# A change to a kernel

A Trainium2 kernel in raw Bass. Each change is traced through the code before it is run; then its result is given, and at the end why.

## The inputs

From the reference program:

~~~python
kernel_name = 'mk_gnn_preln_d4_gnn_r8_56a604'
~~~

The reference program's inputs, by name, type and shape:

~~~text
x: float32 [384, 512]
src: int32 [12672]
dst: int32 [12672]
edge_attr_128: float32 [12672, 128]
edge_type_2: int32 [12672]
L0_gnn_Wq: float32 [512, 512]
L0_gnn_Wk: float32 [512, 512]
L0_gnn_Wv: float32 [512, 512]
L0_gnn_bq: float32 [512]
L0_gnn_bk: float32 [512]
L0_gnn_bv: float32 [512]
L1_gnn_basis1: float32 [30, 512, 512]
L1_gnn_att1: float32 [2, 30]
L1_gnn_gate_w1: float32 [2, 512, 1]
L1_gnn_root1: float32 [512, 512]
L1_gnn_bias1: float32 [512]
L1_gnn_basis2: float32 [30, 512, 512]
L1_gnn_att2: float32 [2, 30]
L1_gnn_gate_w2: float32 [2, 512, 1]
L1_gnn_root2: float32 [512, 512]
L1_gnn_bias2: float32 [512]
L2_gnn_W1: float32 [512, 1024]
L2_gnn_att_src1: float32 [8, 128]
L2_gnn_att_dst1: float32 [8, 128]
L2_gnn_b1: float32 [1024]
L2_gnn_W2: float32 [1024, 512]
L2_gnn_att_src2: float32 [8, 64]
L2_gnn_att_dst2: float32 [8, 64]
L2_gnn_b2: float32 [512]
L3_gnn_W1: float32 [512, 640]
L3_gnn_b1: float32 [512]
L3_gnn_W2: float32 [512, 512]
L3_gnn_b2: float32 [512]
L3_gnn_W_ih: float32 [1536, 512]
L3_gnn_W_hh: float32 [1536, 512]
L3_gnn_b_ih: float32 [1536]
L3_gnn_b_hh: float32 [1536]
L3_gnn_gamma: float32 [512]
L3_gnn_beta: float32 [512]
L3_gnn_run_mean: float32 [512]
L3_gnn_run_var: float32 [512]
~~~

## The kernel

This version passes the check below. Parts that the changes do not touch are left out, as marked.

~~~python
from contextlib import ExitStack
import concourse.bass as bass
import concourse.mybir as mybir
from concourse.alu_op_type import AluOpType as ALU
ACT = mybir.ActivationFunctionType
AX_X = mybir.AxisListType.X
F32 = mybir.dt.float32
F32R = mybir.dt.float32r
BF16 = mybir.dt.bfloat16
F16 = mybir.dt.float16
I32 = mybir.dt.int32
P = 128
N = 384
NT = N // P
F = 512
FC = F // P
E = 12672
ET = E // P
ED = 128
HEADS = 8
D0 = F // HEADS
BASES = 30
REL = 2
LN_EPS = 1e-5
BN_EPS = 1e-5
SLOPE = 0.2
FAR = -1e30
C1, C2 = 128, 64
HALF = F // 2
SLOT = 2048
GR = 64
PJ = BASES // 2
PM = 3
TB = PJ // PM
PB = HALF // GR * TB
PS, DS = 4, 4
DB = BASES // 2
EB = 3
SR, VR = 6, 8
NB = 6
BW = N // NB
SLACK = 400
KEY = 1024
LB = 9
WIN = 128
LW = 27
STEP = 105
PAD = 12
LAG = 3
EA = 6
XR, AHEAD = 6, 3
LC = 3
LU = 6
def blocks_of(t):
    per = E // NB
    return [m for m in range(NB) if P * t - SLACK < per * (m + 1) and P * (t + 1) + SLACK > per * m]
VISITS = [(t, m) for t in range(ET) for m in blocks_of(t)]
FIRST = [min(v for v, (t, b) in enumerate(VISITS) if b == m) for m in range(NB)]
LAST = [max(v for v, (t, b) in enumerate(VISITS) if b == m) for m in range(NB)]
PLAIN = [sum(1 for u in range(v + 1) if u not in LAST) for v in range(len(VISITS))]
UPTO = [max(v for v, (u, b) in enumerate(VISITS) if u == t) + 1 for t in range(ET)]
def build(nc, a, out):
    with ExitStack() as ctx:
        def sb(name, shape, dt=F32):
            return ctx.enter_context(nc.sbuf_tensor(name, shape, dt))
        def sem(name):
            return ctx.enter_context(nc.semaphore(name))
        ps = ctx.enter_context(nc.psum_tensor("ps", [P, 8, 512], F32))
        mixm = sb("mixm", [P, 26624])
        ring_d = mixm[:, 0:DS * SLOT].rearrange("p (k n) -> p k n", k=DS)
        ring_p = mixm[:, DS * SLOT:DS * SLOT + PS * PM * F].rearrange("p (k n) -> p k n", k=PS)
        spread = mixm[:, 18432:18432 + 2 * PJ * REL * GR].rearrange("p (l j r n) -> p l j r n", l=2, j=PJ, r=REL)
        w_mix = [mixm[:, o:o + 4096] for o in (14336, 22528)]
        def w_rows(l, r, c):
            return w_mix[l][:, (r * FC + c) * F:(r * FC + c + 1) * F]
        with nc.sbuf_tensor("node_head", [P, 7168], F32), nc.sbuf_tensor("gxr", [P, 2, NT, F], F32R) as gxr:
            gx_hi, gx_lo = gxr[:, 0], gxr[:, 1]
        node = sb("node", [P, 10752])
# ... lines 79 to 89 left out
        h = sb("h", [P, NT, F])
        hT = sb("hT", [P, FC, N])
        att = h[:, :, 0:N]
        rows = sb("rows", [P, 3, F])
# ... lines 94 to 121 left out
        gate = sb("gate", [P, NT, REL])
        ga_w = [mixm[:, 18432:22528].rearrange("p (c n) -> p c n", c=FC),
                mixm[:, 0:4096].rearrange("p (c n) -> p c n", c=2 * FC)]
        ga_wT = [mixm[:, 14336:18432].rearrange("p (j n) -> p j n", j=HEADS),
                 mixm[:, 4096:8192].rearrange("p (j n) -> p j n", j=FC)]
        ga_b = mixm[:, 8192:9728]
        C = [C1, C2]
        hx = [node[:, 0:NT * HEADS * (c + 1)].rearrange("p (t h n) -> p t h n", t=NT, h=HEADS) for c in C]
        o_ga = [node[:, 3096:6168].rearrange("p (t n) -> p t n", t=NT),
                node[:, 1560:3096].rearrange("p (t n) -> p t n", t=NT)]
        oT = node[:, 6168:9240].rearrange("p (c n) -> p c n", c=2 * FC)
        far = node[:, 9240:10392].rearrange("p (t n) -> p t n", t=NT)
        wa = [sb("wa0", [P, FC, 40]), sb("wa1", [P, 2 * FC, 40])]
        ga_a1 = sb("ga_a1", [P, FC, 40])
        waT = [mixm[0:40, 13696:14208], mixm[0:40, 14336:15360]]
        aT = mixm[0:40, 13696:14080]
        pick = sb("pick", [48, HEADS], F32R)
        pick2 = sb("pick2", [48, 2, HEADS])
        acols = sb("acols", [P, NT, 40])
        rfull = sb("rfull", [P, NT, 2, HEADS])
        rcols = sb("rcols", [P, NT, 2, 32], F32R)
        far_max = sb("far_max", [P, NT, HEADS])
        far_m = sb("far_m", [P, NT, HEADS])
        as02 = sb("as02", [P, NT, HEADS])
        den = sb("den", [P, 2, NT])
        rec = sb("rec", [P, 2, NT])
        lsum = sb("lsum", [P, NT])
        lmax = sb("lmax", [P, NT])
        w_hh = mixm[:, 18432:24576].rearrange("p (c n) -> p c n", c=FC)
        w1a = mixm[:, 24576:26624].rearrange("p (c n) -> p c n", c=FC)
        w_ih = mixm[:, 10240:16384].rearrange("p (c n) -> p c n", c=FC)
        w2 = mixm[:, 16384:18432].rearrange("p (c n) -> p c n", c=FC)
        w1b = sb("w1b", [P, F])
        b_hh = rows[:].rearrange("p a n -> p (a n)")
        b_ih = mixm[:, 8192:9728]
        b1 = mixm[:, 9728:10240]
        agg = mixm[:, 0:1536].rearrange("p (t n) -> p t n", t=NT)
        aggT = mixm[:, 1536:3072].rearrange("p (c n) -> p c n", c=FC)
        ls_exp = mixm[:, 4096:5632].rearrange("p (t n) -> p t n", t=NT)
        mT = mixm[:, 4096:5632].rearrange("p (c n) -> p c n", c=FC)
        bn_rows = mixm[:, 5632:6656].rearrange("p (a n) -> p a n", a=2)
        gh = node[:, 0:4608].rearrange("p (t n) -> p t n", t=NT)
        got = [node[:, 4608:9216].rearrange("p (q n) -> p q n", q=LB),
               mixm[:, 18432:23040].rearrange("p (q n) -> p q n", q=LB)]
        ea = [node[:, 9216:10368].rearrange("p (m n) -> p m n", m=LB // LC),
              mixm[:, 24576:25728].rearrange("p (m n) -> p m n", m=LB // LC)]
        tmp = node[:, 4608:9216].rearrange("p (q n) -> p q n", q=LB)
        pre = [mixm[:, o:o + F] for o in (1536, 2048, 2560, 3584, 6656, 7168)]
        idx = sb("idx", [P, ET], I32)
        bn = sb("bn", [P, 5, FC])
# ... lines 172 to 175 left out
        with nc.sbuf_tensor("early", [P, 1472], F32) as early:
# ... lines 177 to 185 left out
        with nc.sbuf_tensor("mats", [P, 4, NT, N], F32) as mats:
            cnt, cntT = mats[:, 0], mats[:, 1]
        with nc.sbuf_tensor("mats_head", [P, 2, NT, N], F32), nc.sbuf_tensor("counts", [P, 2, NT, N], F32R) as counts:
# ... lines 189 to 192 left out
        ex = [mats[:, 1 + k] for k in range(3)]
        ex += [mixm[:, 10240 + k * NT * N:10240 + (k + 1) * NT * N].rearrange("p (t n) -> p t n", t=NT)
               for k in range(XR - 3)]
        zs = mixm[:, 3072:3584]
        sq = [at.rearrange("p (e n) -> p e n", e=3) for at in (mixm[:, 7680:8064], node[:, 10368:10752])]
        oh_w = oh_r[:].rearrange("p k (e n) -> p k e n", e=3)
        nodes_dram = nc.dram_tensor("nodes_scratch", (N, F), F32, kind="Internal").ap()
# ... lines 200 to 292 left out
        ls_max = sem("ls_max")
# ... lines 294 to 296 left out
        bn_ok = sem("bn_ok")
# ... lines 298 to 301 left out
        gh_mm = sem("gh_mm")
        gh_ok = sem("gh_ok")
# ... lines 304 to 326 left out
        bank = [ps[:, b, :] for b in range(8)]
        def bank3(b, w):
            return bank[b][:, 0:NT * w].rearrange("p (t n) -> p t n", t=NT)
        def cols(t):
            return slice(t * P, (t + 1) * P)
        YB = [5, 0, 4, 5, 0, 4, 5, 0]
        OB = [1, 2, 3]
        HX = [(0, 0, 1), (1, 0, 2), (2, 0, 3), (0, 1, 2), (1, 1, 3), (2, 1, 2)]
        HX_AS = [[2, 1, 2, 1, 2, 1, 2, 1], [3] * HEADS]
        HX_PV = [[4, 4, 4], [4, 4]]
# ... lines 337 to 341 left out
        HB = [[0, 4, 5, 1] if s == 2 else [0, 1, 2, 3] for s in range(5)]
        GB = [2, 3, 1, 2, 3, 1, 2, 3, 1]
        NB3 = [7, 0, 1]
        HALVES = [slice(0, HALF), slice(HALF, F)]
        GK = [(2 + k) % 8 for k in range(12)]
        GI = {(t, e): 3 * t + e + 1 + (e == 2 and t == NT - 1) for t in range(NT) for e in range(3)}
        GP = [(t, c) for t in range(NT) for c in (HALVES if t == NT - 1 else [slice(0, F)])]
        block = ctx.enter_context(nc.Block())
        @block.sync
        def _(sp):
# ... lines 352 to 354 left out
            def load_p(b):
                if b >= PS:
                    sp.wait_ge(p_used, b - PS + 1)
                sp.dma_start(ring_p[:, b % PS, :], a["basis_p"][b]).then_inc(ld_p[b % PS], 16)
# ... lines 359 to 390 left out
            sp.wait_ge(hx_mm, 2 * NT)
            sp.dma_start(w_hh, a["w_hh"]).then_inc(ld_l3, 16)
            sp.dma_start(w2, a["w2"]).then_inc(ld_ih, 16)
            def edges(i):
                e = i % 2
                for m in range(LB // LC):
                    if i >= 2:
                        sp.wait_ge(sum_ok, (i - 2) * LB + LC * m + LC)
                    at = i * (LB // LC) + m
                    sp.dma_start(ea[e][:, m:m + 1, :], a["edge_attr"][:, at:at + 1, :]).then_inc(ld_ea[e][m], 16)
# ... lines 401 to 416 left out
        def _(pool):
            nc.gpsimd.iota(iota32[:], [[1, N]], base=0, channel_multiplier=0,
                           allow_small_or_imprecise_dtypes=True)
            nc.gpsimd.iota(keys, [[KEY, 2], [1, N]], base=0, channel_multiplier=0,
                           allow_small_or_imprecise_dtypes=True)
            for f, end in ((lo_f, 0), (hi_f, 1)):
                t = 0
                while t < ET:
                    edge = min(blocks_of(t)) if end == 0 else max(blocks_of(t)) + 1
                    u = t
                    while u < ET and edge == (min(blocks_of(u)) if end == 0 else max(blocks_of(u)) + 1):
                        u += 1
                    nc.gpsimd.memset(f[:, t:u], float(BW * edge))
                    t = u
            for w in range(0, ET, LW):
                nc.gpsimd.memset(start_f[:, w:min(w + LW, ET)], float(STEP * (w // LW) - PAD))
            nc.gpsimd.iota(pidx[:], [[0, 1]], base=0, channel_multiplier=1,
                           allow_small_or_imprecise_dtypes=True).then_inc(consts, 1)
            def load_d(k):
                if k >= DS:
                    pool.wait_ge(mix_done, 4 * (k - DS) + 4)
                pool.dma_start(ring_d[:, k % DS, :], a["basis_d"][k]).then_inc(ld_d[k % DS], 16)
            def spread_out(l):
                for j in range(PJ):
                    for r in range(REL):
                        ins = nc.gpsimd.tensor_scalar(spread[:, l, j, r, :], place[:], pairc[:, l, j, r:r + 1], None,
                                                      ALU.mult)
                    if j % PM == PM - 1:
                        ins.then_inc(sp_ok, 1)
            pool.wait_ge(ld_sp, 16)
            pool.wait_ge(place_ok, 1)
            spread_out(0)
            pool.wait_ge(ld_x, 16)
            pool.dma_start(rows[:, 0], a["rows"][0].partition_broadcast(P)).then_inc(ld_row0, 16)
            pool.dma_start(mixc[:], a["mixc"].partition_broadcast(P)).then_inc(ld_mixc, 16)
            pool.wait_ge(ld_l0, 32)
            for k in range(DS):
                load_d(k)
            spread_out(1)
            for k in range(DS, 2 * DB):
                load_d(k)
            for n in range(2 * HEADS):
                pool.wait_ge(exg_ok, n + 1)
                hd = n % HEADS
                nc.gpsimd.tensor_tensor(ex[hd % XR], ex[hd % XR], cnt, ALU.mult).then_inc(pg_ok, 1)
            pool.wait_ge(pn_st, 16)
            def gathers(i):
                e = i % 2
                for q in range(LB):
                    if i >= 2:
                        pool.wait_ge(lo_ok, (i - 2) * LB + q + 1)
                    nc.gpsimd.indirect_dma_start(
                        out=got[e][:, q, :], out_offset=None, in_=nodes_dram,
                        in_offset=bass.IndirectOffsetOnAxis(ap=idx[:, i * LB + q:i * LB + q + 1], axis=0)
                    ).then_inc(ld_got[e][q // LC], 16)
            pool.wait_ge(ld_idx, 16)
            gathers(0)
            pool.wait_ge(gh_mm, NT * 3)
            for i in range(1, ET // LB):
                gathers(i)
        @block.scalar
        def _(act):
            def ln_act(s, before=None):
                act.wait_ge(ln_var, s + 1)
                nc.scalar.activation(lnv[:], ve[:], ACT.Ln).then_inc(s_step, 1)
                act.wait_ge(s_step, (s if before is None else before) + 1)
                nc.scalar.activation(y0[:], lnv[:], ACT.Exp, scale=-0.5).then_inc(ln_y, 1)
                act.wait_ge(ln_scale, s + 1)
                for t in (0, 2):
                    nc.scalar.activation(h[:, t, :], x[:, t, :], ACT.Relu, bias=nbias[:, t:t + 1],
                                         scale=rstd[:, t:t + 1]).then_inc(h_ok, 1)
            def hT_act(s):
                for c in (1, 3):
                    act.wait_ge(hT_mm, FC * s + c + 1)
                    nc.scalar.copy(hT[:, c, :], bank[HB[s][c]][:, 0:N]).then_inc(hT_s, 1)
            def rows_out(n):
                act.wait_ge(p_used, TB * (n + 1))
                l, q = divmod(n, HALF // 64)
                for r in range(REL):
                    to = w_rows(l, r, q // 2)[64 * (q % 2):64 * (q % 2) + 64, :]
                    nc.scalar.copy(to, bank[6 + n % 2][64 * r:64 * r + 64, :]).then_inc(w_cp, 1)
# ... lines 498 to 520 left out
            def block_out(m):
                act.wait_ge(blk_mm, m + 1)
                half = slice(BW * (m % 2), BW * (m % 2) + BW)
                for e, cT in enumerate((c1T, c0T)):
                    nc.scalar.copy(cT[half, m // 2, :], bank[4 + m % 2][BW * e:BW * (e + 1), 0:N]).then_inc(blk_cp, 1)
# ... lines 526 to 553 left out
            def attention_act(g):
# ... lines 555 to 559 left out
                def hx_out(n):
                    t, part, b = HX[n]
                    act.wait_ge(hx_mm, 2 * NT * g + n + 1)
                    nc.scalar.copy(hx[g][:, t, part * heads:(part + 1) * heads, 0:nh],
                                   bank[b][:, 0:heads * nh].rearrange("p (h n) -> p h n", h=heads)).then_inc(hx_ok, 1)
# ... lines 565 to 569 left out
                def low(hd):
                    n = g * HEADS + hd
                    act.wait_ge(rb_mm, 2 * n + 2)
                    if g or hd >= XR:
                        act.wait_ge(pv_mm, g * HEADS + max(hd - XR + 1, 0))
                    for t in range(NT):
                        nc.scalar.activation(ex[hd % XR][:, t, :], bank[6 + hd % 2][:, 0:N], ACT.Identity,
                                             bias=as02[:, t, hd:hd + 1]).then_inc(low_ok, 1)
                low(0)
                low(1)
                for hd in range(HEADS):
                    act.wait_ge(lr_ok, g * HEADS + hd + 1)
                    nc.scalar.activation(ex[hd % XR], ex[hd % XR], ACT.Exp).then_inc(exg_ok, 1)
                    if g == 0 and hd < NT:
                        hx_out(NT + hd)
                    if g == 1 and hd in (0, 3):
                        hx_out(NT + 1 + hd // 3)
                    if hd + 2 < HEADS:
                        low(hd + 2)
            def staged(n, b):
                act.wait_ge(av_mm, n + 1)
                nc.scalar.copy((waT[0], waT[1][:, 0:F], waT[1][:, F:2 * F])[n], bank[b][0:40, :]).then_inc(av_ok, 1)
            def folded(g, b):
                act.wait_ge(wa_mm, g + 1)
                kc = FC * (g + 1)
                nc.scalar.copy(wa[g][:], bank[b][:, 0:kc * 40].rearrange("p (c n) -> p c n", c=kc)).then_inc(wa_ok, 1)
# ... lines 596 to 612 left out
            for e in range(2):
                act.wait_ge(bnr_mm, e + 1)
                nc.scalar.copy(bn_rows[:, e, :], bank[(7, 0)[e]]).then_inc(bn_ok, 1)
            ln_act(3, 4)
            hT_act(4)
# ... lines 618 to 624 left out
            def window_out(w):
                act.wait_ge(scat, min((w + 1) * LW, ET))
                if w:
                    act.wait_ge(z_used, w)
                nc.scalar.copy(zs, bank[7][:, :]).then_inc(z_ok, 1)
            def square(t):
                k = t // 3
                if k >= 2:
                    act.wait_ge(ow_ok, k - 1)
                nc.scalar.activation(sq[k % 2][:, t % 3, :], iota32[:, 0:WIN], ACT.Square,
                                     bias=dstw_f[:, t:t + 1], scale=-1.0).then_inc(sq_ok, 1)
            def marks(k):
                act.wait_ge(sq_ok, 3 * k + 3)
                if k >= 3:
                    act.wait_ge(scat, 3 * (k - 2))
                nc.scalar.activation(oh_w[:, k % 3], sq[k % 2], ACT.Relu, bias=ones[:, 0:1], scale=-1.0
                                     ).then_inc(ow_ok, 1)
            def upper(base, e, q, first):
                act.wait_ge(sum_ok, base + (q + 1))
                if not (first and q < 3):
                    act.wait_ge(scat, base + (q - 2))
                nc.scalar.activation(m_hi[:, q % 3, :], got[e][:, q, :], ACT.Relu).then_inc(hi_ok, 1)
            def upper_all():
                for q in range(LB):
                    upper(0, 0, q, True)
                with act.Fori(0, ET // LB // 2) as j:
                    for e in (1, 0):
                        for q in range(LB):
                            upper(j * (2 * LB) + (2 - e) * LB, e, q, False)
# ... lines 654 to 676 left out
            def update_gate(t):
                act.wait_ge(gz_v, t + 1)
                nc.scalar.activation(gz[:, t % 2], gz[:, t % 2], ACT.Sigmoid).then_inc(gz_s, 1)
            def reset_gate(n):
                t, c = GP[n]
                act.wait_ge(gr_v, n + 1)
                nc.scalar.activation(gr[:, t % 2, c], gr[:, t % 2, c], ACT.Sigmoid).then_inc(gr_s, 1)
            def candidate(n):
                t, c = GP[n]
                act.wait_ge(gn_v, n + 1)
                nc.scalar.activation(gn[:, t % 2, c], gn[:, t % 2, c], ACT.Tanh).then_inc(gn_s, 1)
# ... lines 688 to 696 left out
        def _(dve):
            steps = [0]
            def link(ins):
                steps[0] += 1
                ins.then_inc(v_step, 1)
                dve.wait_ge(v_step, steps[0])
            def ln_vec(s, fill=(), ready=None):
                for t in range(NT):
                    if ready is not None:
                        ready(t)
                    ins = nc.vector.bn_stats(stats[:, t, :], x[:, t, :])
                link(ins)
                for t in range(NT):
                    ins = nc.vector.bn_aggr(mv[:, t, :], stats[:, t, :])
                ln_rest(s, ins, fill)
# ... lines 712 to 726 left out
            def hT_vec(s):
                for c in (0, 2):
                    dve.wait_ge(hT_mm, FC * s + c + 1)
                    nc.vector.tensor_copy(hT[:, c, :], bank[HB[s][c]][:, 0:N]).then_inc(hT_v, 1)
            flat = mixc[:].rearrange("p l b r -> p (l b) r")
            def mix(u):
# ... lines 733 to 758 left out
            def gated(l, r):
                for t in range(NT):
                    dve.wait_ge(gx_hi_ok, NT * (REL * l + r) + t + 1)
                    nc.vector.scalar_tensor_tensor(out=gx_lo[:, t, :], in0=h[:, t, :], scalar=gate[:, t, r:r + 1],
                                                   in1=gx_hi[:, t, :].bitcast(F32), op0=ALU.mult,
                                                   op1=ALU.subtract).then_inc(gx_ok, 1)
# ... lines 765 to 802 left out
            dve.wait_ge(hT_s, 2)
            nc.vector.reduce_sum(hsum[:], hT[:], AX_X).then_inc(hsum_ok, 1)
            def make_s(k, at):
                nc.vector.tensor_scalar(oh_s[:, k, :], keys[:, 0, :], src_f[:, at], None, ALU.is_equal)
            def make_d(k, m, at):
                nc.vector.tensor_scalar(oh_d[:, k], keys[:, :, BW * m:BW * (m + 1)], v_f[:, at], None,
                                        ALU.is_equal).then_inc(oh_ok, 1)
            def visited(v):
                if v in LAST:
                    dve.wait_ge(blk_mm, LAST.index(v) + 1)
                else:
                    dve.wait_ge(oh_used, PLAIN[v])
# ... lines 815 to 835 left out
            def both_types(k):
                dve.wait_ge(blk_cp, 4 * (k + 1))
                nc.vector.tensor_tensor(cntT[:, k, :], c0T[:, k, :].bitcast(F32),
                                        c1T[:, k, :].bitcast(F32), ALU.add).then_inc(cntT_ok, 1)
# ... lines 840 to 911 left out
            def add_second(t):
                dve.wait_ge(rg_mm, NT + t + 1)
                nc.vector.tensor_tensor(x[:, t, :], x[:, t, :], bank[OB[t]], ALU.add).then_inc(x2_ok, 1)
                dve.wait_ge(x2_ok, t + 1)
# ... lines 916 to 919 left out
            def attention_vec(g):
# ... lines 921 to 951 left out
                def leaky(hd):
                    n = done + hd
                    dve.wait_ge(rb_mm, 2 * n + 1)
                    for t in range(NT):
                        dve.wait_ge(low_ok, NT * n + t + 1)
                        ins = nc.vector.scalar_tensor_tensor(
                            out=ex[hd % XR][:, t, :], in0=bank[4 + hd % 2][:, 0:N], scalar=acols[:, t, hd:hd + 1],
                            in1=ex[hd % XR][:, t, :], op0=ALU.add, op1=ALU.max)
                    ins.then_inc(lr_ok, 1)
# ... lines 961 to 973 left out
                def residual(k):
                    at = slice(2 * C2 * k, 2 * C2 * (k + 1))
                    dve.wait_ge(pv_used, HEADS + 2 * k + 2)
                    link(nc.vector.tensor_tensor(x[:, :, at], x[:, :, at], o_ga[1][:, :, at], ALU.add))
                    for t in range(NT):
                        ins = nc.vector.bn_stats(part_stats[:, t, k, :], x[:, t, at])
                    return ins
                for hd in range(AHEAD):
                    leaky(hd)
                for hd in range(HEADS):
                    if hd + AHEAD < HEADS:
                        leaky(hd + AHEAD)
                    normalise(hd)
                    if g == 1 and hd in (5, 6, 7):
                        for k in {5: (0, 1), 6: (2,), 7: (3,)}[hd]:
                            ins = residual(k)
# ... lines 990 to 1002 left out
            link(nc.vector.tensor_tensor(bn_y1[:], bn_s[:, 0, :], bn[:, 2, :], ALU.mult))
            nc.vector.tensor_tensor(bn_s[:, 1, :], bn[:, 1, :], bn_y1[:], ALU.subtract).then_inc(bn_ok, 1)
            link(attention_vec(1))
            for t in range(NT):
# ... lines 1007 to 1011 left out
            def edge_sum(base, n, e, q):
                if q % LC == 0:
                    dve.wait_ge(ld_got[e][q // LC], n * LC)
                dve.wait_ge(pre_mm, base + (q + 1 - EA))
                nc.vector.tensor_tensor(got[e][:, q, :], got[e][:, q, :], bank[4 + q % 3], ALU.add).then_inc(sum_ok, 1)
            def early_sum(q):
                if q % LC == 0:
                    dve.wait_ge(ld_got[0][q // LC], 16 * LC)
                dve.wait_ge(early_ok, q + 1)
                nc.vector.tensor_tensor(got[0][:, q, :], got[0][:, q, :], pre[q], ALU.add).then_inc(sum_ok, 1)
            def lower(base, e, q):
                dve.wait_ge(hi_ok, base + (q + 1))
                nc.vector.scalar_tensor_tensor(out=m_lo[:, q % 3, :], in0=got[e if q >= 0 else 1 - e][:, q % LB, :],
                                               scalar=0.0, in1=m_hi[:, q % 3, :].bitcast(F32), op0=ALU.max,
                                               op1=ALU.subtract).then_inc(lo_ok, 1)
            def messages(base, n, e, first, width):
                for q in range(LB):
                    if not first:
                        edge_sum(base, n, e, q)
                    if width == WIN and not (first and q < 4):
                        dve.wait_ge(scat, base + (q - 3))
                    if width == N:
                        if not (first and q < 3):
                            dve.wait_ge(scat, base + (q - 2))
                        nc.vector.tensor_scalar(oh_r[:, q % 3, :], iota32[:], dst_f[:, bass.ds(base + q, 1)], None,
                                                ALU.is_equal)
                    if q >= first:
                        lower(base, e, q - 1)
            def nodes(early):
                dve.wait_ge(ld_l3, 80)
                for t in range(NT):
                    dve.wait_ge(pn_mm, t + 1)
                    nc.vector.tensor_tensor(agg[:, t, :], bank[NB3[t]], b1, ALU.add).then_inc(pn_ok, 1)
                dve.wait_ge(ld_b3, 16)
                link(nc.vector.tensor_tensor(b_hh[:, 0:2 * F], b_hh[:, 0:2 * F], b_ih[:, 0:2 * F], ALU.add))
                for n in range(NT * 3):
                    t, gate_ = divmod(n, 3)
                    if n == 1:
                        for j in range(NT):
                            ins = nc.vector.tensor_tensor(x[:, j, :], x[:, j, :], h[:, j, :], ALU.add)
                        link(ins)
                    if n == 2:
                        dve.wait_ge(bn_ok, 3)
                        for j in range(NT):
                            ins = nc.vector.tensor_tensor(h[:, j, :], h[:, j, :], bn_rows[:, 0, :], ALU.mult)
                        link(ins)
                    if n == 3:
                        dve.wait_ge(ls_sum, 1)
                        link(nc.vector.tensor_tensor(lsum[:], smax[:], lsum[:], ALU.add))
                        for j in range(NT):
                            ins = nc.vector.tensor_scalar(x[:, j, :], x[:, j, :], lsum[:, j:j + 1], None, ALU.subtract)
                        link(ins)
                    if n == 4:
                        for j in range(NT):
                            ins = nc.vector.tensor_tensor(x[:, j, :], x[:, j, :], bn_rows[:, 1, :], ALU.add)
                        link(ins)
                    if n in (5, 6):
                        for q in range(3 * n - 15, 3 * n - 12):
                            early_sum(q)
                    if n == 7:
                        for q in range(EA, LB):
                            edge_sum(0, 16, 0, q)
                    if n == NT * 3 - 1:
                        for q in range(early):
                            lower(0, 0, q)
                    dve.wait_ge(gh_mm, n + 1)
                    nc.vector.tensor_tensor(gh[:, t, gate_ * F:(gate_ + 1) * F], bank[GB[n]],
                                            b_hh[:, gate_ * F:(gate_ + 1) * F], ALU.add).then_inc(gh_ok, 1)
            at_branch = steps[0]
            with dve.If(strays > 0):
                nodes(0)
                messages(0, 16, 0, 1, N)
                with dve.Fori(0, ET // LB // 2) as j:
                    for e in (1, 0):
                        messages(j * (2 * LB) + (2 - e) * LB, j * 16 + 16 * (2 - e), e, 0, N)
            steps[0] = at_branch
            with dve.Else():
                nodes(2)
                for i in range(ET // LB):
# ... lines 1091 to 1100 left out
            def update_sum(t):
                dve.wait_ge(gi_mm, GI[t, 0])
                nc.vector.tensor_tensor(gz[:, t % 2], bank[GK[GI[t, 0]]], gh[:, t, F:2 * F], ALU.add).then_inc(gz_v, 1)
            def reset_sum(n):
                t, c = GP[n]
                dve.wait_ge(gi_mm, GI[t, 1] + n - t)
                nc.vector.tensor_tensor(gr[:, t % 2, c], bank[GK[GI[t, 1] + n - t]][:, c], gh[:, t, c], ALU.add).then_inc(gr_v, 1)
            def update_used(t):
                dve.wait_ge(gz_s, t + 1)
                link(nc.vector.tensor_tensor(gd[:, t % 2], gz[:, t % 2], h[:, t, :], ALU.mult))
                nc.vector.tensor_tensor(x[:, t, :], x[:, t, :], gd[:, t % 2], ALU.add)
                return nc.vector.scalar_tensor_tensor(out=gz[:, t % 2], in0=gz[:, t % 2], scalar=1.0,
                                                      in1=bn_rows[:, 0, :], op0=ALU.subtract, op1=ALU.mult)
            def reset_used(n):
                t, c = GP[n]
                dve.wait_ge(gr_s, n + 1)
                link(nc.vector.tensor_tensor(gr[:, t % 2, c], gr[:, t % 2, c], gh[:, t, 2 * F:3 * F][:, c], ALU.mult))
                return nc.vector.tensor_tensor(gr[:, t % 2, c], gr[:, t % 2, c], b_ih[:, 2 * F:3 * F][:, c], ALU.add)
            def candidate_sum(n):
                t, c = GP[n]
                dve.wait_ge(gi_mm, GI[t, 2] + n - t)
                nc.vector.tensor_tensor(gn[:, t % 2, c], bank[GK[GI[t, 2] + n - t]][:, c], gr[:, t % 2, c], ALU.add
                                        ).then_inc(gn_v, 1)
            def blend(n):
                t, c = GP[n]
                dve.wait_ge(gn_s, n + 1)
                link(nc.vector.tensor_tensor(gn[:, t % 2, c], gn[:, t % 2, c], gz[:, t % 2, c], ALU.mult))
                nc.vector.tensor_tensor(x[:, t, c], x[:, t, c], gn[:, t % 2, c], ALU.subtract).then_inc(out_ok, 1)
# ... lines 1129 to 1146 left out
        def _(pe):
            def chain(o, pairs, first=True, last=True):
                for n, (l, r) in enumerate(pairs):
                    ins = nc.tensor.matmul(o, l, r, start=first and n == 0, stop=last and n == len(pairs) - 1)
                return ins
            def transpose_h(s, ready):
                for t in range(NT):
                    ready(t)
                    for c in range(FC):
                        ins = nc.tensor.transpose(bank[HB[s][c]][:, cols(t)], h[:, t, cols(c)], ident[:])
                        if t == NT - 1:
                            ins.then_inc(hT_mm, 1)
            def normalised(s):
                def ready(t):
                    if t == 1:
                        pe.wait_ge(h_v, s + 1)
                    else:
                        pe.wait_ge(h_ok, 2 * s + 1 + t // 2)
                return ready
            folds = [(0, 0, j, 4) for j in range(HEADS)] + [(1, half, j, 6 + half) for half in range(2) for j in range(FC)]
            def attention_vectors(count):
                for g, half, j, b in folds[:count]:
                    if j == 0:
                        pe.wait_ge(ld_gaT[g], 16)
                        pe.wait_ge(ld_gaa, 48)
                    ins = nc.tensor.matmul(bank[b][0:40, :], ga_a[g][:, j, :], ga_wT[g][:, j, half * F:(half + 1) * F],
                                           start=j == 0, stop=j == HEADS // (g + 1) - 1)
                    if j == HEADS // (g + 1) - 1:
                        ins.then_inc(av_mm, 1)
                del folds[:count]
            def fold(g, b):
                pe.wait_ge(av_ok, 2 * g + 1)
                for c in range(FC * (g + 1)):
                    ins = nc.tensor.transpose(bank[b][:, 40 * c:40 * (c + 1)], waT[g][:, cols(c)], ident[0:40, 0:40])
                ins.then_inc(wa_mm, 1)
            def mix_rows(b):
                n = b // TB
                if b % PB < TB:
                    pe.wait_ge(sp_ok, b // PB * TB + b % TB + 1)
                if b % TB == 0 and n >= 2:
                    pe.wait_ge(w_cp, REL * (n - 1))
                pe.wait_ge(ld_p[b % PS], 16 * (b // PS + 1))
                for m in range(PM):
                    j = b % TB * PM + m
                    ins = nc.tensor.matmul(bank[6 + n % 2], spread[:, b // PB, j].rearrange("p r n -> p (r n)"),
                                           ring_p[:, b % PS, m * F:(m + 1) * F], start=j == 0, stop=j == PJ - 1)
                ins.then_inc(p_used, 1)
# ... lines 1194 to 1200 left out
                def from_root(t):
                    chain(bank[OB[t]], [(hT[:, c, cols(t)], roots[:, l, c, :]) for c in range(FC)], last=False)
# ... lines 1203 to 1220 left out
                def products(c, last=False):
                    for t in range(NT):
                        ins = chain(bank[OB[t]], [(yT[:, r * FC + c, cols(t)], w_rows(l, r, c)) for r in range(REL)],
                                    first=False, last=last)
                        if last:
                            ins.then_inc(rg_mm, 1)
# ... lines 1227 to 1244 left out
            pe.wait_ge(ld_l0, 32)
            chain(bank[0][:, 0:N], [(wqkv[:, c, 0:2 * D0], hT[:, c, :]) for c in range(FC)]).then_inc(l0_mm, 1)
            def values():
                for t in range(NT):
                    ins = chain(bank3(2, D0)[:, t, :], [(hT[:, c, cols(t)], wqkv[:, c, 2 * D0:3 * D0])
                                                        for c in range(FC)])
                ins.then_inc(l0_mm, 1)
            def mean_value():
                pe.wait_ge(hsum_ok, 1)
                pe.wait_ge(ld_wvm, 16)
                chain(bank[3][:, 0:F - D0], [(hsum[:, c:c + 1].to_broadcast([P, P]), wvm[:, c, :])
                                             for c in range(FC)]).then_inc(l0_mm, 1)
            def zeros(banks, first):
                for b in banks:
                    ins = nc.tensor.matmul(bank[b], zero[:, 0:1].to_broadcast([P, P]),
                                           zero[:, 0:1].to_broadcast([P, 512]), start=first, stop=not first)
                return ins
            def count(s, k, m, first, last):
                for_s, for_d = oh_s[:, s, :], oh_d[:, k].rearrange("p e n -> p (e n)")
                return nc.tensor.matmul(bank[4 + m % 2][:, 0:N], for_d, for_s, start=first, stop=last)
# ... lines 1265 to 1295 left out
            for k in range(NT):
# ... lines 1297 to 1301 left out
                pe.wait_ge(blk_cp, (4, 10, 12)[k])
                nc.tensor.matmul(bank[3 + k][:, 0:N], qT[:, cols(k)], kT, start=True, stop=True).then_inc(sc_mm, 1)
            mix_rows(12)
            mix_rows(13)
# ... lines 1306 to 1315 left out
            ins.then_inc(o7_mm, 1)
            chain(bank[5][:, 0:N], [(ones[:], cnt[:, t, :]) for t in range(NT)]).then_inc(deg_mm, 1)
            for b in range(15, 18):
                mix_rows(b)
# ... lines 1320 to 1328 left out
            def attention(g):
                nh, kc, inT = C[g], FC * (g + 1), (oT if g else hT)
                done = g * HEADS
                pe.wait_ge(wa_ok, g + 1)
                chain(bank[4][0:40, 0:N], [(wa[g][:, c, :], inT[:, c, :]) for c in range(kc)]).then_inc(aT_mm, 1)
                if g == 0:
                    attention_vectors(1)
# ... lines 1336 to 1346 left out
                def project(count):
                    for n, c in steps[:count]:
                        t, part, b = HX[n]
                        if n >= NT and c == 0:
                            pe.wait_ge(hx_ok, 2 * NT * g + n - 1)
                        ins = nc.tensor.matmul(bank[b][:, 0:w], inT[:, c, cols(t)],
                                               ga_w[g][:, c, part * w:(part + 1) * w],
                                               start=c == 0, stop=c == kc - 1)
                        if c == kc - 1:
                            ins.then_inc(hx_mm, 1)
                    del steps[:count]
# ... lines 1358 to 1370 left out
                for t in range(NT):
                    ins = nc.tensor.transpose(bank[4][0:64, cols(t)],
                                              rcols[:, t].rearrange("p e n -> p (e n)").bitcast(F32), ident[:])
                ins.then_inc(rT_mm, 1)
                pe.wait_ge(rT_ok, g + 1)
                def row_terms(hd):
                    n = done + hd
                    if hd >= 2:
                        pe.wait_ge(lr_ok, n - 1)
                    for e in range(2):
                        both = slice(32 * e, 32 * e + 2 * HEADS)
                        if n < 2 and e == 1:
                            pe.wait_ge(av_ok, n + 2)
                        nc.tensor.matmul(bank[4 + 2 * e + hd % 2][:, 0:N],
                                         pick[both, hd:hd + 1].to_broadcast([2 * HEADS, P]),
                                         rT[both, :], start=True, stop=True).then_inc(rb_mm, 1)
# ... lines 1387 to 1391 left out
                for hd in range(HEADS):
# ... lines 1393 to 1405 left out
                    for j in range(NT):
                        ins = chain(o[:, j, :], [(ex[hd % XR][:, t, cols(j)], hx[g][:, t, hd, :])
                                                 for t in range(NT)])
                    ins.then_inc(pv_mm, 1)
                    if g == 1 and HEADS // 2 <= hd < HEADS // 2 + EA // 2:
                        for q in range(2 * hd - HEADS, 2 * hd - HEADS + 2):
                            if q % LC == 0:
                                pe.wait_ge(ld_ea[0][q // LC], 16)
                            if q >= 2:
                                pe.wait_ge(early_ok, q - 1)
                            nc.tensor.matmul(bank[2 + q % 2], ea[0][:, q // LC, cols(q % LC)], w1b[:], start=True,
                                             stop=True).then_inc(early_mm, 1)
            transpose_h(3, normalised(2))
# ... lines 1419 to 1425 left out
            for c in range(2 * FC):
                if c == 2 * FC - 1:
                    pe.wait_ge(wa_ok, 2)
                for t in range(NT):
                    ins = nc.tensor.transpose(bank[c][:, cols(t)], o_ga[0][:, t, cols(c)], ident[:])
                ins.then_inc(oT_mm, 1)
            pe.wait_ge(oT_v, FC)
            pe.wait_ge(oT_s, FC)
            pe.wait_ge(set_ok, 2)
            attention(1)
            pe.wait_ge(bn_ok, 1)
            for e in range(2):
                if e:
                    pe.wait_ge(pv_used, 2 * HEADS - 1)
                for c in range(FC):
                    ins = nc.tensor.matmul(bank[(7, 0)[e]][:, cols(c)], bn_s[:, e, c:c + 1].to_broadcast([P, P]),
                                           ident[:], start=True, stop=True)
                ins.then_inc(bnr_mm, 1)
            def edge_part(base, n, e, q, first):
                if q % LC == 0:
                    pe.wait_ge(ld_ea[e][q // LC], n)
                if not first:
                    pe.wait_ge(sum_ok, base + (q - 2))
                nc.tensor.matmul(bank[4 + q % 3], ea[e][:, q // LC, cols(q % LC)], w1b[:], start=True, stop=True
                                 ).then_inc(pre_mm, 1)
            for q in range(EA, LB):
                edge_part(0, 16, 0, q, True)
            pe.wait_ge(bn_ok, 3)
            transpose_h(4, normalised(3))
            pe.wait_ge(hT_v, 2 * 5)
            pe.wait_ge(hT_s, 2 * 5)
            pe.wait_ge(ld_l3, 80)
            for t in range(NT):
                chain(bank[NB3[t]], [(hT[:, c, cols(t)], w1a[:, c, :]) for c in range(FC)]).then_inc(pn_mm, 1)
            for n in range(NT * 3):
                t, gate_ = divmod(n, 3)
                if n == 2:
                    pe.wait_ge(pn_ok, NT)
                if n >= 3:
                    pe.wait_ge(gh_ok, n - 2)
                chain(bank[GB[n]], [(hT[:, c, cols(t)], w_hh[:, c, gate_ * F:(gate_ + 1) * F])
                                    for c in range(FC)]).then_inc(gh_mm, 1)
            def scatter_all(base, q):
                pe.wait_ge(lo_ok, base + (q + 1))
                for c in range(FC):
                    for m in (m_hi, m_lo):
                        ins = nc.tensor.matmul(bank[c][:, PAD:PAD + N], m[:, q % 3, cols(c)], oh_r[:, q % 3, :],
                                               start=False, stop=False)
                ins.then_inc(scat, 1)
            def scatter(t):
                if t and t % LW == 0:
                    pe.wait_ge(z_ok, t // LW)
                if t % 3 == 0:
                    pe.wait_ge(ow_ok, t // 3 + 1)
                pe.wait_ge(lo_ok, t + 1)
                for m in (m_hi, m_lo):
                    ins = nc.tensor.matmul(bank[7], oh_w[:, t // 3 % 3, t % 3, :], m[:, t % 3, :],
                                           start=m is m_hi and t % LW == 0,
                                           stop=m is m_lo and (t % LW == LW - 1 or t == ET - 1))
                ins.then_inc(scat, 1)
            def sums_all():
                for q in range(LAG, LB):
                    scatter_all(0, q - LAG)
                with pe.Fori(0, ET // LB // 2) as j:
                    for e in (1, 0):
                        for q in range(LB):
                            edge_part(j * (2 * LB) + (2 - e) * LB, j * 16 + 16 * (2 - e), e, q, False)
                            scatter_all(j * (2 * LB) + (2 - e) * LB, q - LAG)
                for q in range(LB - LAG, LB):
                    scatter_all(ET - LB, q)
            def sums_windows():
                def add_window(w):
                    pe.wait_ge(z_ok, w + 1)
                    final = w == (ET - 1) // LW
                    for c in range(FC):
                        ins = nc.tensor.matmul(bank[c][:, w * STEP:w * STEP + WIN], zs[:, cols(c)], ident[:],
                                               start=False, stop=final)
                        if final:
                            ins.then_inc(sums_ok, 1)
                    if not final:
                        ins.then_inc(z_used, 1)
                for t in range(LAG, ET):
                    if t >= LB:
                        edge_part(t - t % LB, t // LB // 2 * 16 + 16, t // LB % 2, t % LB, False)
                    scatter(t - LAG)
                    if t > LW and t % LW == 7:
                        add_window(t // LW - 1)
                for t in range(ET - LAG, ET):
# ... lines 1514 to 1526 left out
            for c in range(FC):
                for k in range(FC):
                    if c == 0:
                        pe.wait_ge((aggT_v, aggT_s)[k % 2], k // 2 + 1)
                    ins = nc.tensor.matmul(bank[4 + c][:, 0:N], w2[:, k, cols(c)], aggT[:, k, :], start=k == 0,
                                           stop=k == FC - 1)
                ins.then_inc(mT_mm, 1)
            def gate_sum(k, t, e, cs):
                at = (F, 0, 2 * F)[e]
                if k > 8:
                    pe.wait_ge((gz_v, gr_v, gn_v)[k - 9], 1)
                for c in range(FC):
                    if k == 1:
                        pe.wait_ge(mT_ok, c + 1)
                    ins = nc.tensor.matmul(bank[GK[k]][:, cs], mT[:, c, cols(t)],
                                           w_ih[:, c, at + cs.start:at + cs.stop], start=c == 0, stop=c == FC - 1)
                ins.then_inc(gi_mm, 1)
# ... lines 1544 to 1549 left out
def kernel(**inputs):
    import numpy as np
    import concourse.bacc as bacc
    from concourse.bass_utils import run_bass_kernel_spmd
    def get(name):
        return np.asarray(inputs[name])
    def chunks(w):
        return w.reshape(-1, P, w.shape[1]).transpose(1, 0, 2)
    def by_rows(basis):
        return basis.reshape(TB, PM, 2, HALF // GR, GR, F).transpose(3, 0, 2, 4, 1, 5).reshape(PB, P, PM * F)
    def by_pairs(basis):
        return basis.reshape(DB, 2, 2, P, F).transpose(0, 3, 1, 2, 4).reshape(DB, P, SLOT)
    basis = [get("L1_gnn_basis1"), get("L1_gnn_basis2")]
    att = np.stack([get("L1_gnn_att1"), get("L1_gnn_att2")]).reshape(2, REL, PJ, 2)
    fold_in = np.zeros((P, HEADS + FC, 40), np.float32)
    for e, n in enumerate(("src", "dst")):
        one, two = get(f"L2_gnn_att_{n}1"), get(f"L2_gnn_att_{n}2")
        for hd in range(HEADS):
            fold_in[:, hd, 32 * e + hd] = one[hd]
            fold_in[C2 * (hd % 2):C2 * (hd % 2) + C2, HEADS + hd // 2, 32 * e + hd] = two[hd]
    lay = {
        "x": chunks(get("x")),
        "edge": np.stack([get(n).reshape(ET, P).T for n in ("src", "dst", "edge_type_2")], axis=1),
        "wqkv": chunks(np.concatenate([get(f"L0_gnn_W{n}")[:, F - D0:] for n in "qkv"], axis=1)),
        "bqk": np.concatenate([get("L0_gnn_bq")[F - D0:], get("L0_gnn_bk")[F - D0:]])[:, None],
        "wvm": chunks(get("L0_gnn_Wv")[:, :F - D0]),
        "rows": np.stack([get("L0_gnn_bv"), get("L1_gnn_bias1"), get("L1_gnn_bias2")]),
        "mixc": np.stack([get("L1_gnn_att1").T, get("L1_gnn_att2").T]),
        "gw": np.stack([get(f"L1_gnn_gate_w{l}")[:, :, 0].reshape(REL, FC, P).transpose(2, 1, 0) for l in (1, 2)], axis=1),
        "roots": np.stack([chunks(get("L1_gnn_root1")), chunks(get("L1_gnn_root2"))], axis=1),
        "pairc": np.repeat(att.transpose(3, 0, 2, 1), GR, axis=0),
        "basis_p": np.concatenate([by_rows(b[:, :HALF]) for b in basis]),
        "basis_d": np.concatenate([by_pairs(b[:, HALF:]) for b in basis]),
        "ga_w1": chunks(get("L2_gnn_W1")),
        "ga_w1T": chunks(get("L2_gnn_W1").T),
        "ga_w2": chunks(get("L2_gnn_W2")),
        "ga_w2T": chunks(get("L2_gnn_W2").T),
        "ga_a": fold_in,
        "ga_b": np.concatenate([get("L2_gnn_b1"), get("L2_gnn_b2")]),
        "edge_attr": get("edge_attr_128").T.reshape(ED, ET // LC, LC * P),
        "w1a": chunks(get("L3_gnn_W1").T[:F]),
        "w1b": get("L3_gnn_W1").T[F:],
        "b1": get("L3_gnn_b1"),
        "w2": chunks(get("L3_gnn_W2").T),
        "w_ih": chunks(get("L3_gnn_W_ih").T),
        "w_hh": chunks(get("L3_gnn_W_hh").T),
        "b_ih": get("L3_gnn_b_ih"),
        "b_hh": get("L3_gnn_b_hh"),
        "bn": np.stack([get(f"L3_gnn_{n}").reshape(FC, P).T for n in ("gamma", "beta", "run_mean", "run_var", "b2")], axis=1),
    }
    nc = bacc.Bacc("TRN2", target_bir_lowering=False, num_devices=1)
    arrays, aps = {}, {}
    for name, v in lay.items():
        v = np.ascontiguousarray(v)
        arrays[f"{name}_dram"] = v
        aps[name] = nc.dram_tensor(f"{name}_dram", v.shape, mybir.dt.from_np(v.dtype), kind="ExternalInput").ap()
    out = nc.dram_tensor("out_dram", (N, F), F32, kind="ExternalOutput").ap()
    build(nc, aps, out.rearrange("(t p) n -> p t n", p=P))
    r = run_bass_kernel_spmd(nc, [arrays], core_ids=[0])
    return r.results[0]["out_dram"]
~~~

## The check

Each version is built for the chip and then run in the instruction-level simulator with its race detector on. The run must end, and the outputs must be finite and agree with the reference within bounds. A version can fail by a data race, a semaphore race, a deadlock, NaN or inf, wrong values, a read of memory that it has not written, or a refusal by the build. The simulator fills memory that was never written with NaN and refuses most reads of bytes that still belong to an earlier tile.

## Change 1, to the kernel above

~~~diff
--- before.py
+++ after.py
@@ -147,7 +147,7 @@
         rec = sb("rec", [P, 2, NT])
         lsum = sb("lsum", [P, NT])
         lmax = sb("lmax", [P, NT])
-        w_hh = mixm[:, 18432:24576].rearrange("p (c n) -> p c n", c=FC)
+        w_hh = mixm[:, 18432:24576].rearrange("p (g c n) -> p g c n", g=3, c=FC)
         w1a = mixm[:, 24576:26624].rearrange("p (c n) -> p c n", c=FC)
         w_ih = mixm[:, 10240:16384].rearrange("p (c n) -> p c n", c=FC)
         w2 = mixm[:, 16384:18432].rearrange("p (c n) -> p c n", c=FC)
@@ -463,6 +463,8 @@
             def gathers(i):
                 e = i % 2
                 for q in range(LB):
+                    if i == 1 and q % FC == 0:
+                        pool.wait_ge(gh_mm, NT * (q // FC + 1))
                     if i >= 2:
                         pool.wait_ge(lo_ok, (i - 2) * LB + q + 1)
                     nc.gpsimd.indirect_dma_start(
@@ -470,9 +472,7 @@
                         in_offset=bass.IndirectOffsetOnAxis(ap=idx[:, i * LB + q:i * LB + q + 1], axis=0)
                     ).then_inc(ld_got[e][q // LC], 16)
             pool.wait_ge(ld_idx, 16)
-            gathers(0)
-            pool.wait_ge(gh_mm, NT * 3)
-            for i in range(1, ET // LB):
+            for i in range(ET // LB):
                 gathers(i)
         @block.scalar
         def _(act):
@@ -1045,7 +1045,7 @@
                 dve.wait_ge(ld_b3, 16)
                 link(nc.vector.tensor_tensor(b_hh[:, 0:2 * F], b_hh[:, 0:2 * F], b_ih[:, 0:2 * F], ALU.add))
                 for n in range(NT * 3):
-                    t, gate_ = divmod(n, 3)
+                    gate_, t = divmod(n, NT)
                     if n == 1:
                         for j in range(NT):
                             ins = nc.vector.tensor_tensor(x[:, j, :], x[:, j, :], h[:, j, :], ALU.add)
@@ -1458,12 +1458,12 @@
             for t in range(NT):
                 chain(bank[NB3[t]], [(hT[:, c, cols(t)], w1a[:, c, :]) for c in range(FC)]).then_inc(pn_mm, 1)
             for n in range(NT * 3):
-                t, gate_ = divmod(n, 3)
+                gate_, t = divmod(n, NT)
                 if n == 2:
                     pe.wait_ge(pn_ok, NT)
                 if n >= 3:
                     pe.wait_ge(gh_ok, n - 2)
-                chain(bank[GB[n]], [(hT[:, c, cols(t)], w_hh[:, c, gate_ * F:(gate_ + 1) * F])
+                chain(bank[GB[n]], [(hT[:, c, cols(t)], w_hh[:, gate_, c, :])
                                     for c in range(FC)]).then_inc(gh_mm, 1)
             def scatter_all(base, q):
                 pe.wait_ge(lo_ok, base + (q + 1))
@@ -1592,7 +1592,7 @@
         "b1": get("L3_gnn_b1"),
         "w2": chunks(get("L3_gnn_W2").T),
         "w_ih": chunks(get("L3_gnn_W_ih").T),
-        "w_hh": chunks(get("L3_gnn_W_hh").T),
+        "w_hh": chunks(get("L3_gnn_W_hh").T).reshape(P, FC, 3, F).transpose(0, 2, 1, 3),
         "b_ih": get("L3_gnn_b_ih"),
         "b_hh": get("L3_gnn_b_hh"),
         "bn": np.stack([get(f"L3_gnn_{n}").reshape(FC, P).T for n in ("gamma", "beta", "run_mean", "run_var", "b2")], axis=1),
~~~

### Trace

1. Hunks in order.
 - `w_hh` keeps mixm 18432:24576 but is viewed as `[P, 3, 4, 512]` (gate, chunk, column).
 - `gathers(i)` gains, for i == 1 and q in {0, 4, 8}, a wait on `gh_mm` of `NT * (q // FC + 1)`. It writes `got[e]` and increments `ld_got`.
 - The separate `gathers(0)` and the wait `gh_mm >= NT * 3` are removed. One loop covers i = 0..10.
 - `nodes` on DVE: `gate_, t = divmod(n, NT)`. This touches `gh`, `b_hh` and `bank[GB[n]]`.
 - PE: the same divmod, with rhs `w_hh[:, gate_, c, :]`.
 - Host: the `w_hh` array is reshaped and transposed.

2. Does the host layout match the view? `W_hh.T` is [512, 1536], and `chunks` gives [128, 4, 1536] with entry [p, c, k]. `reshape(P, FC, 3, F)` splits k into g*512 + n. `transpose(0, 2, 1, 3)` gives [128, 3, 4, 512] with [p, g, c, n] = old [p, c, g*512+n]. `np.ascontiguousarray` lays it out before the dram tensor is made. The SBUF view is "p (g c n) -> p g c n" over 6144 columns, and 3*4*512 = 6144. Both sides of `sp.dma_start(w_hh, a["w_hh"])` have shape [128, 3, 4, 512] and one contiguous run per partition. Dim 0 is the partitions, so no later dim steps across partitions. The old rhs `w_hh[:, c, gate_*F:(gate_+1)*F]` and the new `w_hh[:, gate_, c, :]` name the same values.

3. Does the matmul stay legal? The rhs is [128, 512] float32 with unit step, and the output is `bank[GB[n]]`, one full bank of 512 fp32. lhsT is `hT[:, c, cols(t)]`, [128, 128]. All of this is as before.

4. Do PE and DVE agree on (gate, t)? With NT = 3, n = 0 gives (0,0), n = 1 (gate 0, t 1), n = 2 (0, 2), n = 3 (1, 0), n = 5 (1, 2), n = 8 (2, 2), by the same formula on both engines. DVE writes `gh[:, t, gate_*F:...]` with bias `b_hh[:, gate_*F:...]`. All nine pairs appear once. The later readers `gh[:, t, F:2*F]`, `gh[:, t, c]` and `gh[:, t, 2*F:3*F]` find their gates in the same columns.

5. PSUM bank reuse. `GB` = [2,3,1,2,3,1,2,3,1] is indexed by n alone. n = 3 writes bank 2 after `gh_ok >= 1`, the DVE drain of n = 0. n = 8 writes bank 1 after `gh_ok >= 6`, the drain of n = 5, also bank 1. n = 2 takes bank 1, which `NB3[2]` used, after `pn_ok >= 3`. n = 1 takes bank 3, as before. No bank assignment or wait depends on the swapped meaning.

6. Which w_hh bytes do the gathers of i = 1 overwrite? `got[1]` is mixm 18432:23040, 512 columns per q.
 - Gate 0 is 18432:20480, covering q = 0..3 (q = 3 is 19968:20480).
 - Gate 1 is 20480:22528, covering q = 4..7 (q = 7 ends at 22528).
 - Gate 2 is 22528:24576, and q = 8 writes 22528:23040.

7. Do the waits match those boundaries? q = 0 waits `gh_mm >= 3`. That increment sits on the last matmul of n = 2, the last reader of gate 0. q = 4 waits for 6, after n = 5. q = 8 waits for 9, after n = 8. In between, q = 1..3 and 5..7 follow their wait in Pool program order, so they are issued only after it is met. The Trainium skill's TensorE page says matmuls start and complete in program order, so an increment attached to the matmul of n = 2 also covers n = 0 and n = 1. Each chain's increment is on its last matmul. A boundary wrong by one q would have been a race here, and none is.

8. What else did the removed wait guard? It held gathers(1) and everything after it. For i = 2 the destination is `got[0]`, node 4608:9216, and each q waits `lo_ok >= q + 1`. Pool also passes q = 8 of i = 1, and so `gh_mm >= 9`, before any of i = 2. From i = 2 on the state is at least as late as before. Only i = 1, q = 0..7 can move earlier. Other tenants of 18432:23040 are `spread`, `ga_w[0]` and `ring_p`/`w_mix[1]` parts. They all preceded the w_hh load, and PE used w_hh after `pe.wait_ge(ld_l3, 80)`, so the gather follows the load through `gh_mm`. `nodes_dram` and `idx` are ready by `pn_st` and `ld_idx`, both waited before the loop.

9. Readers of the gathers: does `ld_got[1][q // LC]` still count properly? Three DMAs of 16 each give 48, and `edge_sum` waits `n * LC` = 48 for i = 1. The next increments on `ld_got[1]` come from i = 3, behind `lo_ok` waits of i = 1. Each group wait takes the full sum, so no partial count is trusted.

10. Deadlock? Pool stops at q = 0, 4, 8 on `gh_mm`. PE reaches 9 given `gh_ok` up to 6. DVE before n = 5 needs `bn_ok`, `ls_sum` and `ld_b3`. At n = 5, 6 and 7 it needs `ld_got[0]`, all issued by `gathers(0)` earlier. Nothing before gh_mm = 9 needs data of `got[1]` in the printed code, so no cycle forms.

11. gh is now written in another order. Does an early write hit live bytes? `gh` is node 0:4608. n = 1 now writes 1536:2048 and n = 2 writes 3072:3584, earlier than before (formerly n = 3 and n = 6). Those columns held `hx[1]` (0:1560), `o_ga[1]` (1560:3096) and `o_ga[0]` (3096:6168). hx[1] is read by PE pv matmuls, which precede the gh matmuls; DVE waits `gh_mm` >= n + 1 before each write. o_ga[0] is read by the PE transposes into oT, earlier still. o_ga[1] is read by `residual(k)`, which waits `pv_used` up to 16 for k = 3 and links its add. `got[0]` starts at 4608, beyond gh. Node views in lines 79 to 89, and part of the log-softmax code on ACT, are left out; the printed log-softmax buffer `ls_exp` is in mixm.

12. `b_hh` columns: the add of b_ih covers 0:2F and is linked before n = 0, and `ld_b3` is waited first. Gate 1 being read at n = 3 rather than n = 1 is harmless. The interleaved work at n = 1..8 (x, h, lsum, early sums) is keyed on n and does not use t or gate_ (it loops on j), so it keeps its place.

13. Later reads of gh by DVE itself: the last write is still gh[t 2, gate 2] at n = 8, and every other slice is written earlier than that. `update_sum(0)` comes after the whole message phase with its many waits, so the swap exposes no slice to a later write.

14. Strays branch: `nodes(0)` uses the same function, and the Pool and PE loops for the node part are common to both branches. Counts of `gh_mm` and `gh_ok` remain 9.

15. Weighing. No fault was met. The riskiest new access is the gather of i = 1, q = 4 into mixm 20480, next to gate weights still in use. The line `pool.wait_ge(gh_mm, NT * (q // FC + 1))` closes it, since FC slots of 512 columns equal exactly one gate block. What remains is a left-out alias inside node 1536:4608, for which nothing printed argues. The forecast is that the version passes.

Verdict before the run: it passes the check (chance of passing: 93 in 100).

### Result

The version failed with a data race.

~~~text
RaceCondition: Single-core race (core 0)
WRITE(node) without proper synchronization with prior op READ(node) which is Activation instruction #194, but this WRITE is only synchronized with Activation instructions through #193.
Prior Instruction I-1132 : ACT Activation wait:S[ls_max]>=1 out=[dt.float32@mixm_set+4096:[[26624, 128], [1, 512]], dt.float32@lsum_set:[[3, 128], [1, 1]]] in=[dt.float32@node_set+1560:[[10752, 128], [1, 512]], dt.float32@lmax_set:[[3, 128], [1, 1]], 1, 0] func=ActivationFunctionType.Exp 
Current Instruction I-4109 : DVE TensorTensor wait:S[gh_mm]>=2 out=[dt.float32@node_set+1536:[[10752, 128], [1, 512]]] in=[dt.float32@ps_set+1536:[[4096, 128], [1, 512]], dt.float32@rows_set:[[1536, 128], [1, 512]]] op=AluOpType.add  update:S[gh_ok]++1
~~~

## Trying a fix

The message's current instruction is DVE's add behind `gh_mm >= 2`, so n = 1, which writes node 1536:2048. The prior one is ACT's log-softmax Exp, reading 512 columns from node 1560: row t = 0 of `o_ga[1]`. They share 1560:2048. The changed `gate_, t = divmod(n, NT)` in `nodes` sends n = 1 to t = 1, gate 0; before, that slice came at n = 3, after `dve.wait_ge(ls_sum, 1)`. `gh_mm` orders PE's reads, not this ACT read. The new n = 2 writes 3072:3584 and likewise overlaps row t = 2 of `o_ga[1]`, 2584:3096. Only n = 0, at 0:512, stays below 1560. The repair must order the Exp reads before n = 1's add. Moving the existing wait to the n = 1 block covers both early writes and keeps the gate order and early gathers.

~~~diff
--- before.py
+++ after.py
@@ -1051,4 +1051,5 @@
                             ins = nc.vector.tensor_tensor(x[:, j, :], x[:, j, :], h[:, j, :], ALU.add)
                         link(ins)
+                        dve.wait_ge(ls_sum, 1)
                     if n == 2:
                         dve.wait_ge(bn_ok, 3)
@@ -1057,5 +1058,4 @@
                         link(ins)
                     if n == 3:
-                        dve.wait_ge(ls_sum, 1)
                         link(nc.vector.tensor_tensor(lsum[:], smax[:], lsum[:], ALU.add))
                         for j in range(NT):
~~~

The same wait protected node 1536:2048 when that slice was written at n = 3, so it should cover the Exp reads before n = 1 and n = 2 now. The later use of `lsum` still follows it, and no count changes. The new risk is a deadlock if the left-out ACT path to `ls_sum` needs a later `gh_ok`, which is unlikely. A hidden second tenant of node 3072:3584 is the other risk. Both seem small. Chance of passing: 91 in 100.

The patched version passed the check.

The run confirms that having `ls_sum` before n = 1 removes the race and causes no deadlock. It was not run on a chip. The patch cures the fault: the n = 1 and n = 2 adds, which overlap rows that the `Exp` instructions read, now come after `ls_sum`. The try rests on left-out lines, since the increment of `ls_sum` is not printed; that it follows these reads is borne out by the passing run. The wait could also stand at the head of the n = 1 block. "Only n = 0" is false over the loop: n = 3, at 512:1024, and n = 6, at 1024:1536, also stay below 1560.

## Why change 1 failed

The deciding rule is that a write to an aliased buffer must be ordered after the reads of its old data on every engine. The Trainium skill's architecture overview calls unsynchronised access to the same memory a real hazard. Before the change, the first three trips wrote row t = 0, ending at 1536, so the wait came in time. On a chip a late `Exp` would read GRU sums; whether timing ever allows that is not run.

The trace in hindsight. Step 11 went wrong. It found that n = 1 writes 1536:2048 over `o_ga[1]`, then named one reader, "o_ga[1] is read by `residual(k)`", and dismissed the log-softmax because `ls_exp` "is in mixm". That is the output; its input was never asked for. Printed code points to it: `residual` adds `o_ga[1]` into `x`, and `nodes` later subtracts `smax + lsum` from `x`, which suggests that the softmax statistics belong to `o_ga[1]`. The message confirms it: the `Exp` reads node from 1560.

Step 12 stops short: the interleaved work does keep "its place" in n, but its wait on `ls_sum` no longer precedes the first `gh` write at 1536. Step 10 even lists that wait, for deadlock alone. Step 15's claim that nothing printed argues for an alias in 1536:4608 falls with them. The steps on the host layout, PSUM reuse and the gather boundaries, 2 to 7, hold. Step 8 lists `ring_p` among the tenants of mixm 18432:23040, while it lies at 8192:14336. Its "Only i = 1, q = 0..7 can move earlier" is also too narrow: q = 8 and the gathers behind it no longer have those eight to issue after `gh_mm >= 9`, though their own waits still guard them. Neither slip had a part in the failure.

To carry over. When a loop's index-to-slice mapping is permuted, list for each trip the columns it now writes against the waits already passed, including waits attached to unrelated work inside the loop. For each aliased buffer, find the reader on every engine, not only the printed one.
